# A change to a kernel

A Trainium2 kernel in raw Bass. Each change is traced through the code before it is run; then its result is given, and at the end why.

## The inputs

From the reference program:

~~~python
kernel_name = 'mk_xattn_seq_d2_seqx_r4_ddf4c1'
~~~

The reference program's inputs, by name, type and shape:

~~~text
x: float32 [4, 512, 256]
ctx_768: float32 [4, 1601, 192]
L0_xattn_Wq1: float32 [256, 1024]
L0_xattn_Wk1: float32 [256, 1024]
L0_xattn_Wv1: float32 [256, 1024]
L0_xattn_Wo1: float32 [1024, 256]
L0_xattn_bo1: float32 [256]
L0_xattn_Wq2: float32 [256, 1024]
L0_xattn_Wk2: float32 [192, 1024]
L0_xattn_Wv2: float32 [192, 1024]
L0_xattn_Wo2: float32 [1024, 256]
L0_xattn_bo2: float32 [256]
L0_xattn_Wp: float32 [256, 2048]
L0_xattn_bp: float32 [2048]
L0_xattn_Wf: float32 [1024, 256]
L0_xattn_bf: float32 [256]
L0_xattn_g1: float32 [256]
L0_xattn_b1: float32 [256]
L0_xattn_g2: float32 [256]
L0_xattn_b2: float32 [256]
L0_xattn_g3: float32 [256]
L0_xattn_b3: float32 [256]
L1_xattn_sq_w: float32 [256, 256]
L1_xattn_sk_w: float32 [256, 256]
L1_xattn_sv_w: float32 [256, 256]
L1_xattn_so_w: float32 [256, 256]
L1_xattn_so_b: float32 [256]
L1_xattn_cq_w: float32 [256, 256]
L1_xattn_ck_w: float32 [192, 256]
L1_xattn_cv_w: float32 [192, 256]
L1_xattn_co_w: float32 [256, 256]
L1_xattn_co_b: float32 [256]
L1_xattn_n1_g: float32 [256]
L1_xattn_n1_b: float32 [256]
L1_xattn_n2_g: float32 [256]
L1_xattn_n2_b: float32 [256]
L1_xattn_n3_g: float32 [256]
L1_xattn_n3_b: float32 [256]
L1_xattn_n4_g: float32 [256]
L1_xattn_n4_b: float32 [256]
L1_xattn_f1_w1: float32 [256, 1024]
L1_xattn_f1_b1: float32 [1024]
L1_xattn_f1_w2: float32 [1024, 256]
L1_xattn_f1_b2: float32 [256]
L1_xattn_f2_w1: float32 [256, 1024]
L1_xattn_f2_b1: float32 [1024]
L1_xattn_f2_w2: float32 [1024, 256]
L1_xattn_f2_b2: float32 [256]
~~~

## The kernel

This version passes the check below. Parts that the changes do not touch are left out, as marked.

~~~python
from contextlib import ExitStack
import concourse.bass as bass
from concourse import mybir
F32 = mybir.dt.float32
F32R = mybir.dt.float32r
ALU = mybir.AluOpType
ACT = mybir.ActivationFunctionType
AX = mybir.AxisListType
P = 128
B = 4
NQ = 512
DIM = 256
KT = DIM // P
CTX = 192
CROWS = 2 * P
CREST = CTX - P
SC = 1601
SCP = SC + 1
HEADS = 16
FF = 1024
FT = FF // P
EPS = 1e-5
BANK = 512
class Attention:
    def __init__(self, name, layer, keys, cross):
        self.name, self.layer, self.keys, self.cross = name, layer, keys, cross
        self.dh = 64 if layer == 0 else 16
# ... lines 28 to 31 left out
        self.NG = B * self.groups_b
        self.kp = keys + keys % 2
        self.NC = -(-keys // P)
        self.NCP = -(-self.NC // 2)
        self.U = self.NCP * self.G
        self.scale = self.dh ** -0.5
        self.NB = -(-keys // BANK)
        self.blk = keys if self.NB == 1 else 402
        self.block_at = [0] if self.NB == 1 else [0, 400, 800, keys - 402]
        self.rows = self.inner // self.groups_b
    def chunk_rows(self, c):
        return min(P, self.keys - c * P)
    def pair(self, cp):
        return [c for c in (2 * cp, 2 * cp + 1) if c < self.NC]
SELF0 = Attention("self0", 0, NQ, False)
CROSS0 = Attention("cross0", 0, SC, True)
SELF1 = Attention("self1", 1, NQ, False)
CROSS1 = Attention("cross1", 1, SC, True)
VECTORS = [("L0_xattn_bo1", 2), ("L0_xattn_bo2", 2), ("L0_xattn_bp", 16), ("L0_xattn_bf", 2),
           ("L0_xattn_g1", 2), ("L0_xattn_b1", 2), ("L0_xattn_g2", 2), ("L0_xattn_b2", 2),
           ("L0_xattn_g3", 2), ("L0_xattn_b3", 2), ("L1_xattn_so_b", 2), ("L1_xattn_co_b", 2),
           ("L1_xattn_n1_g", 2), ("L1_xattn_n1_b", 2), ("L1_xattn_n2_g", 2), ("L1_xattn_n2_b", 2),
           ("L1_xattn_n3_g", 2), ("L1_xattn_n3_b", 2), ("L1_xattn_n4_g", 2), ("L1_xattn_n4_b", 2),
           ("L1_xattn_f1_b1", 8), ("L1_xattn_f1_b2", 2), ("L1_xattn_f2_b1", 8), ("L1_xattn_f2_b2", 2)]
VEC_AT, _n = {}, 0
for _name, _w in VECTORS:
    VEC_AT[_name] = _n
    _n += _w
NVEC = _n
def words(ap):
    return ap.bitcast(F32) if ap.dtype == F32R else ap
class Program:
    def __init__(self, nc, ins, out, keep):
        self.nc, self.ins, self.out, self.keep = nc, ins, out, keep
        self.phase_sems, self.old_sems, self.handles, self.old_handles = ExitStack(), ExitStack(), [], []
        def dram(name, shape, dt):
            return nc.dram_tensor(name, shape, dt, kind="Internal").ap()
        self.x = dram("x_scratch", [B, P, KT, NQ], F32)
        self.q, self.k, self.v, self.o = {}, {}, {}, {}
        for a in (SELF0, CROSS0, SELF1, CROSS1):
            self.q[a.name] = [dram(f"q_{p}_{a.name}", [a.NG, a.rows, NQ], F32) for p in ("hi", "lo")]
            self.k[a.name] = [dram(f"k_{p}_{a.name}", [a.NG, a.rows, a.kp], F32) for p in ("hi", "lo")]
            self.v[a.name] = dram(f"v_{a.name}", [a.NG, P, a.NC, P], F32)
            self.o[a.name] = [dram(f"o_{p}_{a.name}", [a.NG, P, NQ], F32) for p in ("hi", "lo")]
        self.vec = self.sbuf("vectors", [P, NVEC], F32)
        self.ones = self.sbuf("ones", [P, P], F32)
        self.mean_ones = self.sbuf("mean_ones", [P, P], F32)
        self.ident = self.sbuf("ident", [P, P], F32)
        self.den_pick = self.sbuf("den_pick", [P, 4], F32)
    def sbuf(self, name, shape, dt):
        return self.keep.enter_context(self.nc.sbuf_tensor(name, shape, dt))
    def sem(self, name):
        handle = self.phase_sems.enter_context(self.nc.semaphore(name))
        self.handles.append(handle)
        return handle
    def start_phase(self):
        self.old_sems.close()
        self.old_sems, self.old_handles = self.phase_sems, self.handles
        self.phase_sems, self.handles = ExitStack(), []
    def clear_old(self, pool):
        for handle in self.old_handles:
            pool.sem_clear(handle)
    def vcol(self, name, t):
        at = VEC_AT[name] + t
        return self.vec[:, at:at + 1]
def setup_phase(pr):
    nc = pr.nc
    pr.start_phase()
    vec_loaded, const_step = pr.sem("vec_loaded"), pr.sem("const_step")
    with ExitStack() as st:
        block = st.enter_context(nc.Block())
        @block.sync
        def _(sp):
            sp.dma_start(pr.vec[:], pr.ins["vec"]).then_inc(vec_loaded, 16)
            sp.wait_ge(vec_loaded, 16)
        @block.gpsimd
        def _(pool):
            nc.gpsimd.memset(pr.ones[:], 1.0)
            nc.gpsimd.memset(pr.mean_ones[:], 1.0 / DIM)
            nc.gpsimd.memset(pr.ident[:], 0.0).then_inc(const_step, 1)
            nc.gpsimd.memset(pr.den_pick[:], 0.0).then_inc(const_step, 1)
            pool.wait_ge(const_step, 2)
            nc.gpsimd.affine_select(out=pr.ident[:], in_=pr.ident[:], compare_op=ALU.not_equal, fill=1.0,
                                    base=0, pattern=[[-1, P]], channel_multiplier=1).then_inc(const_step, 1)
            nc.gpsimd.affine_select(out=pr.den_pick[:], in_=pr.den_pick[:], compare_op=ALU.not_equal, fill=1.0,
                                    base=-16, pattern=[[-32, 4]], channel_multiplier=1).then_inc(const_step, 1)
            pool.wait_ge(const_step, 4)
def project_phase(pr, name, after=None, ff=None, attn=None, x_in=None, x_out=None):
    nc = pr.nc
# ... lines 121 to 124 left out
    cross = a is not None and a.cross
# ... lines 126 to 129 left out
    NV = a.NC if attn else 0
    AHEAD = {("mean", 0), ("var", 0), ("scale", 0), ("shift", 0), ("after", 0), ("after", 1), ("residual", 0)}
# ... lines 132 to 135 left out
    vs = [("v", ch) for ch in range(NV)]
# ... lines 137 to 159 left out
    def d_tiles(kind):
        return {"mean": 1, "var": 1, "q": 1, "k": 1, "out": 1, "gate": int(geglu)}.get(kind, 0)
    def a_tiles(kind):
        return {"gate": 1, "v": vhalf}.get(kind, 0)
    PRE = 2
    ND, NA = sum(d_tiles(k) for k, _ in order), sum(a_tiles(k) for k, _ in order)
    GR = 2 if geglu else 3
    NAB = 2 if after else 4
    NSPLIT = qt * (1 + len(kcols))
    SPL = 4
    VPL = 4 if cross and ff else 2
# ... lines 171 to 173 left out
    def ln_no(ln, b):
        return b * n_ln + ln
    def last_ln():
        return n_ln - 1
    def sem(what):
        return pr.sem(f"{name}_{what}")
    w_raw = [sem(f"w_raw{s}") for s in range(5 + bool(ff) + geglu)]
# ... lines 181 to 185 left out
    HALVES = [slice(0, NQ // 2), slice(NQ // 2, NQ)]
    centred = sem("centred")
    squared, inverted, rooted, scaled = sem("squared"), sem("inverted"), sem("rooted"), sem("scaled")
# ... lines 189 to 193 left out
    with ExitStack() as st:
        def sb(what, shape, dt=F32):
            return st.enter_context(nc.sbuf_tensor(f"{name}_{what}", shape, dt))
        weights = []
        def weight(which, p, t, n):
            pair = [sb(f"{which}_{h}", [p, t, n], F32R) for h in ("hi", "lo")]
            weights.append((which, pair[0], pair[1], p, t, n))
            return pair
# ... lines 202 to 230 left out
        ps = st.enter_context(nc.psum_tensor(f"{name}_ps", [P, 8, BANK], F32))
        pieces, split_by = [], {}
        for which, hi, lo, p, t, n in weights:
# ... lines 234 to 250 left out
        NR = len(rooms)
        def raw_piece(i):
            p, t, n = pieces[i][3:6]
            return rooms[i % NR][0:p, 0:t * n].rearrange("p (t n) -> p t n", t=t)
        block = st.enter_context(nc.Block())
        def product3(out, w, wsl, y, ysl, kts):
            n = 0
            for kt in range(kts):
                for wi, yi in ((0, 0), (0, 1), (1, 0)):
                    last = nc.tensor.matmul(out, w[wi][(slice(None), kt) + wsl], y[yi][(slice(None), kt) + ysl],
                                            start=(n == 0), stop=(n == 3 * kts - 1))
                    n += 1
            return last
        def product5(out, x_, xsl, y, ysl):
            pairs = [(x_[0][:, 0], y[0][:, 0]), (x_[0][:, 0], y[1][:, 0]), (x_[1][:, 0], y[0][:, 0]),
                     (x_[0][:, 1], y[0][:, 1])]
            rest = (x_[0], y[1]) if x_ is not c else (x_[1], y[0])
            pairs.append(tuple(t[:, 1] for t in rest))
            for n, (p_, r_) in enumerate(pairs):
                last = nc.tensor.matmul(out, p_[:, xsl], r_[:, ysl], start=(n == 0), stop=(n == 4))
            return last
        def d_count(b, d):
            return PRE + b * ND + d if b is not None else d
        def k_place(m):
            c0, w = kcols[m % len(kcols)]
            return m // len(kcols), c0, w
        @block.sync
        def _(sp):
            def load_x(b):
                sp.dma_start(x_from[:], x_in[bass.ds(b, 1)].rearrange("b p t n -> (b p) t n")).then_inc(x_loaded, 16)
            def load_o(b):
                for h in range(2):
                    sp.dma_start(words(o[h][:]), pr.o[after[0].name][h][bass.ds(b * ko, ko)]
                                 .rearrange("g p n -> p g n")).then_inc(o_loaded, 16)
            def load_context(b):
                sp.dma_start(ctx_raw[:], pr.ins["ctx"][bass.ds(b, 1)].rearrange("b p t s -> (b p) t s"))\
                    .then_inc(ctx_loaded, 16)
            def rows_of(scr, b, m, c0, w):
                flat = scr.rearrange("(b g) r s -> b (g r) s", b=B)
                return flat[bass.ds(b, 1), m * P:(m + 1) * P, c0:c0 + w].rearrange("b r s -> (b r) s")
            def store_split(b, step, d, scr, m, c0, w):
                n = split_no[step]
                sp.wait_ge(d_read, 1 + d_count(b, d) + 1)
                for part, src in zip(scr, (sp_hi, sp_lo)):
                    sp.dma_start(rows_of(part, b, m, c0, w), words(src[:, n % SPL, 0:w]))\
                        .then_inc(split_stored[n % SPL], 16)
# ... lines 297 to 357 left out
        def _(pool):
            pr.clear_old(pool)
            if attn and a.layer == 1:
                pad = v_sb[:].rearrange("p s (h m) -> p (s h) m", m=32)
                nc.gpsimd.memset(pad[:, :, 16:32], 0.0).then_inc(pad_done, 1)
                pool.wait_ge(pad_done, 1)
                nc.gpsimd.memset(pad[:, :, 16:17], 1.0).then_inc(pad_done, 1)
# ... lines 365 to 369 left out
                def d_bank():
                    if b is not None:
                        pe.wait_ge(d_read, 1 + d_count(b, max(d - 3, 0)))
                    return ps[:, d % 4, :]
                def a_bank():
                    pe.wait_ge(a_read, 1 + b * NA + max(ac - NAB + 1, 0))
                    return ps[:, 4 + ac % NAB, :]
                def statistic(src):
                    out = d_bank()
                    for kt in range(KT):
                        last = nc.tensor.matmul(out, pr.mean_ones[:], src[:, kt, :],
                                                start=(kt == 0), stop=(kt == KT - 1))
                    last.then_inc(d_tile, 1)
# ... lines 383 to 458 left out
                def u_round(m):
                    if geglu:
                        act.wait_ge(d_read, 1 + d_count(b, m + 1))
                    else:
                        act.wait_ge(a_read, 1 + b * NA + m + 1)
                    nc.scalar.copy(u[0][:, m, :], uf[:, m % GR, :]).then_inc(u_hi, 1)
# ... lines 465 to 534 left out
                def tile_here():
                    dve.wait_ge(d_tile, d_count(b, d) + 1)
                    return ps[:, d % 4, :]
                def u_low(m):
                    dve.wait_ge(u_hi, b * FT + m + 1)
                    nc.vector.tensor_tensor(u[1][:, m, :], uf[:, m % GR, :], u[0][:, m, :].bitcast(F32),
                                            ALU.subtract).then_inc(u_lo, 1)
# ... lines 542 to 627 left out
def attend_phase(pr, name, a):
    nc = pr.nc
    pr.start_phase()
    G, M, NC, NCP, U, NG, KP, NB, S = a.G, a.M, a.NC, a.NCP, a.U, a.NG, a.kp, a.NB, a.keys
    wide = a.layer == 0
    SLOTS = 3 if a.cross else 4
    RC = SLOTS
    IH = 4 * NB
    NI = IH * G
    NLOAD = 4 if wide else 8
    NLOAD2 = (3 if wide else 1) + (NC * P > S)
    PIECE = P
    E = NC * G
    MXB, SCB = (3, 3) if a.cross else (4, 2)
    assert SLOTS * NI % MXB == 0 and SLOTS * E % SCB == 0
    def chunk_step(cp, h, k):
        return 2 * G * cp + len(a.pair(cp)) * h + k
    def items_until(u):
        return min(NI, -(-(u + 1) * NI // (U - 1)))
    row_at = [min(U - 1, next(u for u in range(U) if items_until(u) >= (h + 1) * IH) + 1) for h in range(G)]
    row_at[G - 1] = U
    def value_at(j):
        return j // 2 * G + G + 1 + j % 2 * (G // 2)
    RAW_AT = value_at(NC - 1) + 1
    MERGE_AT = U + 1
    DEN_AT = U + 3 if wide else RAW_AT + 2
    DEN_COPY_AT = SPREAD_AT = INVERT_AT = DEN_AT + 1
    if wide and NCP > 2:
        RECIP_AT = [DEN_AT + 2 + k for k in range(4)]
        DIVIDE_AT = RECIP_AT[3] + 1
    elif wide:
        RECIP_AT, DIVIDE_AT = [DEN_AT + 2, DEN_AT + 4, DEN_AT + 4, DEN_AT + 5], DEN_AT + 5
    else:
        DIVIDE_AT = DEN_AT + 2
    HIGH_AT = DIVIDE_AT + 1
    LOW_AT = HIGH_AT + 1
    PEEL = max(2, LOW_AT // U)
    assert LOW_AT < (PEEL + 1) * U
    DEN_BACK, DEN_U = DEN_AT // U, DEN_AT % U
# ... lines 667 to 670 left out
    def sem(what):
        return pr.sem(f"{name}_{what}")
    loaded = [sem(f"loaded{r}") for r in range(SLOTS)]
    loaded2 = [sem(f"loaded_second{r}") for r in range(SLOTS)]
    zeros_set, first_zeros, ones_set = sem("zeros_set"), sem("first_zeros"), sem("ones_set")
    item_done, item_read, max_done = sem("item_done"), sem("item_read"), sem("max_done")
    row_done, row_copied = sem("row_done"), sem("row_copied")
    st_done, exp_done, pv_done, pv_copied = sem("st_done"), sem("exp_done"), sem("pv_done"), sem("pv_copied")
    pool_sum, dve_sum, merged = sem("pool_sum"), sem("dve_sum"), sem("merged")
    den_done, den_copied, inverted, divided = sem("den_done"), sem("den_copied"), sem("inverted"), sem("divided")
    spread = sem("spread")
    aux_read = den_copied if wide else divided
    o_hi_done, o_lo_done = sem("o_hi_done"), sem("o_lo_done")
    o_stored = [sem(f"o_stored{s}") for s in range(SLOTS)]
    with ExitStack() as st:
        def sb(what, shape, dt=F32):
            return st.enter_context(nc.sbuf_tensor(f"{name}_{what}", shape, dt))
        MR = 64 if wide else 96
        ROWS = 65 if wide else P
        kst = [sb(f"k_stack{r}", [P, G, KP], F32R) for r in range(SLOTS)]
        qst = [sb(f"q_stack{r}", [P, G, NQ], F32R) for r in range(SLOTS)]
# ... lines 692 to 694 left out
        prob = sb("prob", [P, RC, G, 2, BANK])
        blk_max = sb("blk_max", [P, SLOTS, G, 4, NB])
        row_max = sb("row_max", [P, SLOTS, G, 4, 1]) if NB > 1 else blk_max
# ... lines 698 to 701 left out
            den = sb("den", [P, SLOTS, NQ])
        else:
            inv_cols = sb("inv_cols", [P, SLOTS, 4 * G])
        o_full = sb("o_full", [P, SLOTS, NQ])
        o_hi, o_lo = sb("o_hi", [P, SLOTS, NQ], F32R), sb("o_lo", [P, SLOTS, NQ], F32R)
        mx = st.enter_context(nc.psum_tensor(f"{name}_mx", [P, MXB, BANK], F32))
        sc = st.enter_context(nc.psum_tensor(f"{name}_sc", [P, SCB, BANK], F32))
        pv = st.enter_context(nc.psum_tensor(f"{name}_pv", [P, BANK], F32))
        aux = st.enter_context(nc.psum_tensor(f"{name}_aux", [P, BANK], F32))
        block = st.enter_context(nc.Block())
        def prob_of(c, cp, h):
            return prob[:, (c * NCP + cp) % RC, h]
        def groups(eng, body, end):
            for i in range(PEEL):
                body(i // SLOTS, i % SLOTS, i)
            rounds = (NG - PEEL - end) // SLOTS
            with eng.Fori(0, rounds, 1) as q:
                for c in range(PEEL, PEEL + SLOTS):
                    body(q, c, None)
            for i in range(PEEL + SLOTS * rounds, NG):
                body(i // SLOTS, i % SLOTS, i)
        def late(u, at):
            return at // U if at % U == u else 0
        def exists(n, back):
            return n is None or n >= back
        def drain(steps):
            todo = [(g * U + at, g, step) for at, step in steps for g in range(NG - PEEL, NG)
                    if g * U + at >= NG * U]
            for _, g, step in sorted(todo, key=lambda x: x[0]):
                step(g // SLOTS, g % SLOTS)
        @block.sync
        def _(sp):
            def load(q, c):
                r, one = c % SLOTS, bass.ds(SLOTS * q + c, 1)
                k_hi, k_lo = (t[one].rearrange("g (h r) s -> r (g h) s", h=G) for t in pr.k[a.name])
                q_hi, q_lo = (t[one].rearrange("g (h r) s -> r (g h) s", h=G) for t in pr.q[a.name])
                if wide:
                    moves = [(kst[r][0:64], k_hi), (kst[r][64:128], k_lo), (qst[r][0:64], q_hi),
                             (qst[r][64:128], q_hi), (k2[r][0:64], k_hi), (q2[r][0:64], q_lo)]
                else:
                    moves = [(kst[r][16 * n:16 * n + 16], (k_hi, k_lo)[n % 2]) for n in range(4)]
                    moves += [(qst[r][16 * n:16 * n + 16], (q_hi, q_lo)[n // 2]) for n in range(4)]
                vs = pr.v[a.name][one].rearrange("g p c m -> (g p) c m")
                full = S // P
                moves.append((v[r][:, 0:full, :], vs[:, 0:full, :]))
                if full < NC:
                    rows = a.chunk_rows(full)
                    moves.append((v[r][0:rows, full:NC, :], vs[0:rows, full:NC, :]))
                assert len(moves) == NLOAD + NLOAD2
                for m, (dst, src) in enumerate(moves):
                    sp.dma_start(words(dst), src).then_inc(loaded[r] if m < NLOAD else loaded2[r], 16)
            def store(q, c):
                r, i = c % SLOTS, SLOTS * q + c
                sp.wait_ge(o_lo_done, i + 1)
                for dst, src in zip(pr.o[a.name], (o_hi, o_lo)):
                    sp.dma_start(dst[bass.ds(i, 1)].rearrange("i p n -> (i p) n"), words(src[:, r, :]))\
                        .then_inc(o_stored[r], 16)
            def main(q, c, n):
                if n != 0:
                    sp.wait_ge(pv_done, (SLOTS * q + c) * NC)
                if n is None or n + SLOTS - 1 < NG:
                    load(q, c + SLOTS - 1)
                if exists(n, LOW_AT // U):
                    store(q, c - LOW_AT // U)
            for stored in o_stored:
                sp.sem_inc(stored, 1)
            for g in range(SLOTS - 1):
                load(0, g)
            groups(sp, main, SLOTS - 1)
            for g in range(NG - LOW_AT // U, NG):
                store(g // SLOTS, g % SLOTS)
            for r in range(SLOTS):
                sp.wait_ge(o_stored[r], 1 + 32 * len(range(r, NG, SLOTS)))
        @block.gpsimd
        def _(pool):
            pr.clear_old(pool)
            for r in range(SLOTS):
                if not wide and r == 0:
                    pool.wait_ge(first_zeros, 2)
                elif not wide:
                    nc.gpsimd.memset(kst[r][64:P].bitcast(F32), 0.0).then_inc(zeros_set, 1)
                    nc.gpsimd.memset(qst[r][64:P].bitcast(F32), 0.0).then_inc(zeros_set, 1)
                    pool.wait_ge(zeros_set, 2 * r)
                nc.gpsimd.memset(k2[r][MR:MR + 1].bitcast(F32), 1.0).then_inc(ones_set, 1)
                pool.wait_ge(ones_set, r + 1)
            def main(q, c, n):
                i = SLOTS * q + c
                for m, (cp, h) in enumerate(pool_sums):
                    pool.wait_ge(exp_done, i * E + chunk_step(cp, h + 1, 0))
                    if cp == 1:
                        if n != 0:
                            pool.wait_ge(merged, (i - 1) * G + h + 1)
                        other = prob_of(c, 0, h)
                    else:
                        pool.wait_ge(pool_sum, i * len(pool_sums) + m - G + 1)
                        other = prob_sum[:, h]
                    nc.gpsimd.tensor_tensor(prob_sum[:, h], prob_of(c, cp, h), other, ALU.add)\
                        .then_inc(pool_sum, 1)
                    if NCP == 2:
                        pool.wait_ge(pool_sum, i * len(pool_sums) + m + 1)
                        if n != 0:
                            pool.wait_ge(den_done, i)
                        nc.gpsimd.tensor_tensor(chunk_sum[:, h, :], prob_sum[:, h, 0, :], prob_sum[:, h, 1, :],
                                                ALU.add).then_inc(merged, 1)
            if wide:
                groups(pool, main, 1)
        @block.tensor
        def _(pe):
            def item(q, c, n, m):
                r, i = c % SLOTS, SLOTS * q + c
                if m == 0:
                    pe.wait_ge(loaded[r], 16 * NLOAD * (q + c // SLOTS + 1))
                rows = P if wide else 96
                h, t, at = m // IH, m % IH // NB, a.block_at[m % NB]
                if not (n == 0 and m < MXB):
                    pe.wait_ge(item_read, i * NI + m - MXB + 1)
                nc.tensor.matmul(mx[:, (c * NI + m) % MXB, 0:a.blk], qst[r][0:rows, h, t * P:(t + 1) * P],
                                 kst[r][0:rows, h, at:at + a.blk], start=True, stop=True)\
                    .then_inc(item_done, 1)
            def row(q, c, h, n, dens):
                r, i = c % SLOTS, SLOTS * q + c
                if NB > 1:
                    pe.wait_ge(max_done, i * G + h + 1)
                else:
                    pe.wait_ge(item_read, i * NI + (h + 1) * IH)
                if not (n == 0 and h == 0):
                    pe.wait_ge(row_copied, i * G + h)
                if not (isinstance(dens, int) and dens <= 0):
                    pe.wait_ge(aux_read, dens)
                for t in range(4):
                    last = nc.tensor.transpose(aux[0:1, t * P:(t + 1) * P], row_max[:, r, h, t], pr.ident[:])
                last.then_inc(row_done, 1)
            def scores(q, c, u, k, n):
                r, cp, h = c % SLOTS, u // G, u % G
                ch, e = 2 * cp + k, chunk_step(cp, h, k)
                rows, k0 = a.chunk_rows(ch), ch * P
                if not (n == 0 and e < SCB):
                    pe.wait_ge(exp_done, (SLOTS * q + c) * E + e - SCB + 1)
                out = sc[0:rows, (c * E + e) % SCB, :]
                if wide:
                    nc.tensor.matmul(out, kst[r][:, h, k0:k0 + rows], qst[r][:, h, :], start=True, stop=False)
                nc.tensor.matmul(out, k2[r][0:ROWS, h, k0:k0 + rows], q2[r][0:ROWS, h, :],
                                 start=not wide, stop=True).then_inc(st_done, 1)
            def values(q, c, j):
                r, i, cp = c % SLOTS, SLOTS * q + c, j // 2
                pe.wait_ge(exp_done, i * E + min(NC, 2 * cp + 2) * G)
                if j == 0 and not (isinstance(i, int) and i == 0):
                    pe.wait_ge(pv_copied, i)
                rows = a.chunk_rows(j)
                for h in range(G):
                    last = nc.tensor.matmul(pv[h * M:(h + 1) * M, :], v[r][0:rows, j, h * M:(h + 1) * M],
                                            prob_of(c, cp, h)[0:rows, j % 2, :],
                                            start=(j == 0), stop=(j == NC - 1))
                last.then_inc(pv_done, 1)
            def denominators(q, c, rows_before):
                r, i = c % SLOTS, SLOTS * q + c
# ... lines 858 to 866 left out
                else:
                    pe.wait_ge(pv_copied, i + 1)
                    for t in range(4):
                        last = nc.tensor.matmul(aux[:, t * G:(t + 1) * G], o_full[:, r, t * P:(t + 1) * P],
                                                pr.den_pick[:], start=True, stop=True)
                last.then_inc(den_done, 1)
            def spread_inverses(q, c):
                r = c % SLOTS
                pe.wait_ge(inverted, SLOTS * q + c + 1)
                for t in range(4):
                    for h in range(G):
                        of_rows = inv_cols[:, r, t * G + h:t * G + h + 1].to_broadcast([P, M])
                        last = nc.tensor.matmul(aux[h * M:(h + 1) * M, t * P:(t + 1) * P], of_rows, pr.ident[:],
                                                start=True, stop=True)
                last.then_inc(spread, 1)
            def main(q, c, n):
                i, ahead, done = SLOTS * q + c, n != NG - 1, 0
# ... lines 884 to 891 left out
                    def next_item():
                        if todo:
                            item(q, c + 1, None, todo.pop(0))
# ... lines 895 to 927 left out
        def _(act):
            def row_copy(q, c, h):
                r, i = c % SLOTS, SLOTS * q + c
                act.wait_ge(row_done, i * G + h + 1)
                nc.scalar.activation(q2[r][MR:MR + 1, h, :], aux[0:1, :], ACT.Copy, scale=-1.0)\
                    .then_inc(row_copied, 1)
            def exps(q, c, u, known):
                i, cp, h = SLOTS * q + c, u // G, u % G
                back, cpb = -((cp - RC) // NCP), (cp - RC) % NCP
                if exists(known, back):
                    act.wait_ge(pv_done, (i - back) * NC + min(NC, 2 * cpb + 2))
                    if wide:
                        unit = (max(cpb, 1), h)
                        if unit in pool_sums:
                            act.wait_ge(pool_sum, (i - back) * len(pool_sums) + pool_sums.index(unit) + 1)
                        else:
                            act.wait_ge(dve_sum, (i - back) * len(dve_sums) + dve_sums.index(unit) + 1)
                for k, ch in enumerate(a.pair(cp)):
                    rows, e = a.chunk_rows(ch), chunk_step(cp, h, k)
                    act.wait_ge(st_done, i * E + e + 1)
                    nc.scalar.activation(prob_of(c, cp, h)[0:rows, k, :], sc[0:rows, (c * E + e) % SCB, :],
                                         ACT.Exp, scale=a.scale).then_inc(exp_done, 1)
            def raw_copy(q, c):
                i = SLOTS * q + c
                act.wait_ge(pv_done, (i + 1) * NC)
                nc.scalar.copy(o_full[:, c % SLOTS, :], pv[:]).then_inc(pv_copied, 1)
            def den_copy(q, c):
                i = SLOTS * q + c
                act.wait_ge(den_done, i + 1)
                nc.scalar.copy(den[:, c % SLOTS, :], aux[:]).then_inc(den_copied, 1)
            def high_part(q, c):
                i = SLOTS * q + c
                act.wait_ge(divided, i + 1)
                if not (isinstance(i, int) and i < SLOTS):
                    act.wait_ge(o_stored[c % SLOTS], 1 + 32 * (q + c // SLOTS))
                nc.scalar.copy(o_hi[:, c % SLOTS, :], o_full[:, c % SLOTS, :]).then_inc(o_hi_done, 1)
            steps = [(RAW_AT, raw_copy)] + [(DEN_COPY_AT, den_copy)] * wide + [(HIGH_AT, high_part)]
            def main(q, c, n):
                for u in range(U):
                    for at, step in steps:
                        if late(u, at) and exists(n, late(u, at)):
                            step(q, c - late(u, at))
                    exps(q, c, u, n)
                    if u == 0:
                        row_copy(q, c, G - 1)
                    if n != NG - 1:
                        for h in range(G):
                            if row_at[h] == u:
                                row_copy(q, c + 1, h)
            for h in range(G - 1):
                row_copy(0, 0, h)
            groups(act, main, 1)
            drain(steps)
        @block.vector
        def _(dve):
            def items(q, c, done, until):
                r, i = c % SLOTS, SLOTS * q + c
                for n in range(done, until):
                    h, t, nb = n // IH, n % IH // NB, n % NB
                    dve.wait_ge(item_done, i * NI + n + 1)
                    nc.vector.reduce_max(blk_max[:, r, h, t, nb:nb + 1], mx[:, (c * NI + n) % MXB, 0:a.blk], AX.X)\
                        .then_inc(item_read, 1)
                    if NB > 1 and n % IH == IH - 1:
                        dve.wait_ge(item_read, i * NI + n + 1)
                        nc.vector.reduce_max(row_max[:, r, h, :, 0], blk_max[:, r, h], AX.X)\
                            .then_inc(max_done, 1)
            def last_sums(q, c):
                i = SLOTS * q + c
                for n, (cp, h) in enumerate(dve_sums):
                    rows = a.chunk_rows(2 * cp)
                    dve.wait_ge(exp_done, i * E + chunk_step(cp, h + 1, 0))
                    dve.wait_ge(pool_sum, i * len(pool_sums) + len(pool_sums) - G + h + 1)
                    nc.vector.tensor_tensor(prob_sum[0:rows, h, 0, :], prob_sum[0:rows, h, 0, :],
                                            prob_of(c, cp, h)[0:rows, 0, :], ALU.add).then_inc(dve_sum, 1)
            def merge(q, c):
                i = SLOTS * q + c
                if not (isinstance(i, int) and i == 0):
                    dve.wait_ge(den_done, i)
                for h in range(G):
                    dve.wait_ge(pool_sum, i * len(pool_sums) + len(pool_sums) - G + h + 1)
                    dve.wait_ge(dve_sum, i * len(dve_sums) + h + 1)
                    nc.vector.tensor_tensor(chunk_sum[:, h, :], prob_sum[:, h, 0, :], prob_sum[:, h, 1, :],
                                            ALU.add).then_inc(merged, 1)
            def invert(q, c, k):
                dve.wait_ge(den_copied, SLOTS * q + c + 1)
                piece = den[:, c % SLOTS, k * PIECE:(k + 1) * PIECE]
                nc.vector.reciprocal(piece, piece).then_inc(inverted, 1)
            def invert_columns(q, c):
                dve.wait_ge(den_done, SLOTS * q + c + 1)
                nc.vector.reciprocal(inv_cols[:, c % SLOTS, :], aux[:, 0:4 * G]).then_inc(inverted, 1)
            def divide(q, c):
                i = SLOTS * q + c
                if wide:
                    dve.wait_ge(inverted, 4 * (i + 1))
                    inv = den[:, c % SLOTS, :]
                else:
                    dve.wait_ge(spread, i + 1)
                    inv = aux[:]
                dve.wait_ge(pv_copied, i + 1)
                nc.vector.tensor_tensor(o_full[:, c % SLOTS, :], o_full[:, c % SLOTS, :], inv, ALU.mult)\
                    .then_inc(divided, 1)
            def low_part(q, c):
                i = SLOTS * q + c
                dve.wait_ge(o_hi_done, i + 1)
                if not (isinstance(i, int) and i < SLOTS):
                    dve.wait_ge(o_stored[c % SLOTS], 1 + 32 * (q + c // SLOTS))
                nc.vector.tensor_tensor(o_lo[:, c % SLOTS, :], o_full[:, c % SLOTS, :],
                                        o_hi[:, c % SLOTS, :].bitcast(F32), ALU.subtract).then_inc(o_lo_done, 1)
            steps = [(U, last_sums), (MERGE_AT, merge)] * bool(dve_sums)
            if wide:
                steps += [(at, lambda q, c, k=k: invert(q, c, k)) for k, at in enumerate(RECIP_AT)]
            else:
                steps += [(INVERT_AT, invert_columns)]
            steps += [(DIVIDE_AT, divide), (LOW_AT, low_part)]
            def main(q, c, n):
                done = 0
                for u in range(U):
                    extra = [(step, late(u, at)) for at, step in steps if late(u, at) and exists(n, late(u, at))]
                    until = items_until(u)
                    if not wide and extra and extra[0][0] is not low_part:
                        step, back = extra.pop(0)
                        step(q, c - back)
                    while extra or (done < until and n != NG - 1):
                        if done < until and n != NG - 1:
                            items(q, c + 1, done, done + 1)
                            done += 1
                        if extra:
                            step, back = extra.pop(0)
                            step(q, c - back)
            if not wide:
                for t in (kst[0], qst[0]):
                    nc.vector.memset(t[64:P].bitcast(F32), 0.0).then_inc(first_zeros, 1)
            items(0, 0, 0, NI)
            groups(dve, main, 1)
            drain(steps)
def build(nc, ins, out):
    with ExitStack() as keep:
        pr = Program(nc, ins, out, keep)
        w0, w1 = "L0_xattn_", "L1_xattn_"
        setup_phase(pr)
        project_phase(pr, "p0", x_in=ins["x"],
                      attn=(SELF0, w0 + "g1", w0 + "b1", w0 + "Wq1", w0 + "Wk1", w0 + "Wv1"))
        attend_phase(pr, "a0", SELF0)
        project_phase(pr, "p1", x_in=ins["x"], x_out=pr.x, after=(SELF0, w0 + "Wo1", w0 + "bo1"),
                      attn=(CROSS0, w0 + "g2", w0 + "b2", w0 + "Wq2", w0 + "Wk2", w0 + "Wv2"))
        attend_phase(pr, "a1", CROSS0)
        project_phase(pr, "p2", x_in=pr.x, x_out=pr.x, after=(CROSS0, w0 + "Wo2", w0 + "bo2"),
                      ff=("geglu", w0 + "g3", w0 + "b3", w0 + "Wp", w0 + "bp", w0 + "Wf", w0 + "bf"),
                      attn=(SELF1, w1 + "n1_g", w1 + "n1_b", w1 + "sq_w", w1 + "sk_w", w1 + "sv_w"))
        attend_phase(pr, "a2", SELF1)
        project_phase(pr, "p3", x_in=pr.x, x_out=pr.x, after=(SELF1, w1 + "so_w", w1 + "so_b"),
                      ff=("gelu", w1 + "n2_g", w1 + "n2_b", w1 + "f1_w1", w1 + "f1_b1", w1 + "f1_w2", w1 + "f1_b2"),
                      attn=(CROSS1, w1 + "n3_g", w1 + "n3_b", w1 + "cq_w", w1 + "ck_w", w1 + "cv_w"))
        attend_phase(pr, "a3", CROSS1)
        project_phase(pr, "p4", x_in=pr.x, x_out=out, after=(CROSS1, w1 + "co_w", w1 + "co_b"),
                      ff=("gelu", w1 + "n4_g", w1 + "n4_b", w1 + "f2_w1", w1 + "f2_b1", w1 + "f2_w2", w1 + "f2_b2"))
_WEIGHTS = (["L0_xattn_" + w for w in ("Wq1", "Wk1", "Wv1", "Wo1", "Wq2", "Wk2", "Wv2", "Wo2", "Wp", "Wf")]
            + ["L1_xattn_" + w for w in ("sq_w", "sk_w", "sv_w", "so_w", "cq_w", "ck_w", "cv_w", "co_w",
                                         "f1_w1", "f1_w2", "f2_w1", "f2_w2")])
def kernel(**inputs):
    import numpy as _np
    import concourse.bacc as _bacc
    from concourse import mybir as _mybir
    from concourse.bass_utils import run_bass_kernel_spmd as _run
    arr = {k: _np.asarray(v) for k, v in inputs.items()}
    def feature_major(t, p):
        return _np.ascontiguousarray(t.reshape(B, t.shape[1], -1, p).transpose(0, 3, 2, 1))
    arrays = {"x": feature_major(arr["x"], P)}
    twice = _np.r_[0:CTX, P:CTX]
    ctx = _np.zeros((B, SCP, CROWS), arr["ctx_768"].dtype)
    ctx[:, :SC] = arr["ctx_768"][:, :, twice]
    arrays["ctx"] = feature_major(ctx, P)
    arrays["vec"] = _np.ascontiguousarray(
        _np.concatenate([arr[n].reshape(w, P) for n, w in VECTORS]).T)
    for n in _WEIGHTS:
        w = arr[n]
        if n in ("L1_xattn_so_w", "L1_xattn_co_w"):
            wide = _np.zeros((HEADS, 32, DIM), w.dtype)
            wide[:, :16] = w.reshape(HEADS, 16, DIM)
            w = wide.reshape(HEADS * 32, DIM)
        if w.shape[0] == CTX:
            w = w[twice]
        arrays[n] = _np.ascontiguousarray(w)
    nc = _bacc.Bacc("TRN2", target_bir_lowering=False, num_devices=1)
    ins = {n: nc.dram_tensor(n + "_in", t.shape, _mybir.dt.from_np(t.dtype), kind="ExternalInput").ap()
           for n, t in arrays.items()}
    out = nc.dram_tensor("out_x", (B, P, KT, NQ), F32, kind="ExternalOutput").ap()
# ... lines 1115 to 1119 left out
~~~

## The check

Each version is built for the chip and then run in the instruction-level simulator with its race detector on. The run must end, and the outputs must be finite and agree with the reference within bounds. A version can fail by a data race, a semaphore race, a deadlock, NaN or inf, wrong values, a read of memory that it has not written, or a refusal by the build. The simulator fills memory that was never written with NaN and refuses most reads of bytes that still belong to an earlier tile.

## Change 1, to the kernel above

~~~diff
--- before.py
+++ after.py
@@ -73,6 +73,8 @@
             self.k[a.name] = [dram(f"k_{p}_{a.name}", [a.NG, a.rows, a.kp], F32) for p in ("hi", "lo")]
             self.v[a.name] = dram(f"v_{a.name}", [a.NG, P, a.NC, P], F32)
             self.o[a.name] = [dram(f"o_{p}_{a.name}", [a.NG, P, NQ], F32) for p in ("hi", "lo")]
+        self.maxima = [dram(f"maxima{n}", [P, 32], F32) for n in range(2)]
+        self.inverse = [dram(f"inverse{n}", [4, NQ], F32) for n in range(2)]
         self.vec = self.sbuf("vectors", [P, NVEC], F32)
         self.ones = self.sbuf("ones", [P, P], F32)
         self.mean_ones = self.sbuf("mean_ones", [P, P], F32)
@@ -1060,6 +1062,288 @@
             items(0, 0, 0, NI)
             groups(dve, main, 1)
             drain(steps)
+def attend_narrow(pr, name, a):
+    nc = pr.nc
+    pr.start_phase()
+    NC, KP, S, NB, NG = a.NC, a.kp, a.keys, a.NB, a.NG
+    SLOTS = 3 if a.cross else 4
+    RC = 4
+    PAIRS = 2 * 4 * NB
+    NI = 2 * PAIRS
+    E = 4 * NC
+    MXB, SCB = 4, 3
+    LEAD = 4 if a.cross else 5
+    OS = 3
+    T = NG * NC
+    HALF = NQ // 2
+    LAST = a.chunk_rows(NC - 1)
+    NV = 1 + (LAST < P)
+    BACK = 1 if a.cross else 2
+    INVERT_AT = NC + 4 if a.cross else 2 * NC
+    HIGH_AT = NC + 10 if a.cross else 3 * NC
+    def pairs_by(tau):
+        return min(NG * PAIRS, -(-PAIRS * (NC + LEAD + tau + 1) // NC))
+    def sem(what):
+        return pr.sem(f"{name}_{what}")
+    loaded = [sem(f"loaded{s}") for s in range(SLOTS)]
+    v_loaded = [sem(f"v_loaded{s}") for s in range(SLOTS)]
+    fill_set, minus_set, filled, pad_set = sem("fill_set"), sem("minus_set"), sem("filled"), sem("pad_set")
+    item_done, item_read, max_done, turned = sem("item_done"), sem("item_read"), sem("max_done"), sem("turned")
+    max_stored, row_loaded = sem("max_stored"), sem("row_loaded")
+    st_done, exp_done, pv_done, pv_copied = sem("st_done"), sem("exp_done"), sem("pv_done"), sem("pv_copied")
+    den_loaded, inverted, inv_stored = sem("den_loaded"), sem("inverted"), sem("inv_stored")
+    inv_loaded, divided = sem("inv_loaded"), sem("divided")
+    o_hi_done, o_lo_done = sem("o_hi_done"), sem("o_lo_done")
+    o_stored = [sem(f"o_stored{s}") for s in range(OS)]
+    with ExitStack() as st:
+        def sb(what, shape, dt=F32):
+            return st.enter_context(nc.sbuf_tensor(f"{name}_{what}", shape, dt))
+        kst = [sb(f"k_stack{s}", [P, 2, KP], F32R) for s in range(SLOTS)]
+        qst = [sb(f"q_stack{s}", [P, 2, NQ], F32R) for s in range(SLOTS)]
+        v = [sb(f"v{s}", [P, NC, P]) for s in range(SLOTS)]
+        prob = sb("prob", [P, RC, 4, BANK])
+        blk_max = sb("blk_max", [P, 2, 16, NB]) if NB > 1 else None
+        row_max = sb("row_max", [P, 2, 32])
+        row_turned = sb("row_turned", [P, 2, 32])
+        o_full = sb("o_full", [P, OS, NQ])
+        den, inv = sb("den", [P, OS, 16]), sb("inv", [P, OS, NQ])
+        o_hi, o_lo = sb("o_hi", [P, OS, NQ], F32R), sb("o_lo", [P, OS, NQ], F32R)
+        mx = st.enter_context(nc.psum_tensor(f"{name}_mx", [P, MXB, BANK], F32))
+        sc = st.enter_context(nc.psum_tensor(f"{name}_sc", [P, SCB, BANK], F32))
+        pv = st.enter_context(nc.psum_tensor(f"{name}_pv", [P, BANK], F32))
+        block = st.enter_context(nc.Block())
+        fill = prob[0:32].rearrange("p c h n -> p (c h n)")[:, 0:2 * KP].rearrange("p (j s) -> p j s", j=2)
+        def item_of(g):
+            i, m = divmod(g, NI)
+            j, m = divmod(m, NI // 2)
+            t, m = divmod(m, 2 * NB)
+            return i, j, t, m // 2, m % 2
+        @block.sync
+        def _(sp):
+            def load_kq(n):
+                s = n % SLOTS
+                if n >= SLOTS:
+                    sp.wait_ge(st_done, (n - SLOTS + 1) * E)
+                k_hi, k_lo = (t[n].rearrange("(j x) s -> x j s", j=2) for t in pr.k[a.name])
+                q_hi, q_lo = (t[n].rearrange("(j x) s -> x j s", j=2) for t in pr.q[a.name])
+                for part, (k_, q_) in enumerate(((k_hi, q_hi), (k_lo, q_hi), (k_hi, q_lo))):
+                    sp.dma_start(words(kst[s][part:P:4]), k_).then_inc(loaded[s], 16)
+                    sp.dma_start(words(qst[s][part:P:4]), q_).then_inc(loaded[s], 16)
+            def load_v(n):
+                s, vs, full = n % SLOTS, pr.v[a.name][n], NC - (LAST < P)
+                if n >= SLOTS:
+                    sp.wait_ge(pv_done, 2 * (n - SLOTS + 1) * NC)
+                sp.dma_start(v[s][:, 0:full, :], vs[:, 0:full, :]).then_inc(v_loaded[s], 16)
+                if full < NC:
+                    sp.dma_start(v[s][0:LAST, full:NC, :], vs[0:LAST, full:NC, :]).then_inc(v_loaded[s], 16)
+            def store_maxima(n):
+                sp.wait_ge(turned, n + 1)
+                if n >= 2:
+                    sp.wait_ge(row_loaded, 16 * (n - 1))
+                sp.dma_start(pr.maxima[n % 2], row_turned[:, n % 2, :]).then_inc(max_stored, 16)
+            def load_maxima(n):
+                sp.wait_ge(max_stored, 16 * (n + 1))
+                dst = qst[n % SLOTS][63:P:64].rearrange("p j (t b i) -> p (j t) b i", t=4, b=4)
+                src = pr.maxima[n % 2].rearrange("(b x c) i -> x c b i", x=4, c=8)
+                sp.dma_start(words(dst), src[0:2]).then_inc(row_loaded, 16)
+            def load_sums(n):
+                sp.wait_ge(pv_copied, n + 1)
+                sp.dma_start(den[:, n % OS, :], o_full[16:P:32, n % OS, :].rearrange("h (x i) -> h x i", x=32))\
+                    .then_inc(den_loaded, 16)
+            def store_inverses(n):
+                sp.wait_ge(inverted, n + 1)
+                if n >= 2:
+                    sp.wait_ge(inv_loaded, 16 * (n - 1))
+                sp.dma_start(pr.inverse[n % 2].rearrange("h (x i) -> (h x) i", x=32), den[:, n % OS, :])\
+                    .then_inc(inv_stored, 16)
+            def load_inverses(n):
+                sp.wait_ge(inv_stored, 16 * (n + 1))
+                if n >= OS:
+                    sp.wait_ge(divided, n - OS + 1)
+                sp.dma_start(inv[:, n % OS, :], pr.inverse[n % 2].rearrange("(h u) n -> h u n", u=1)
+                             .to_broadcast([4, 32, NQ])).then_inc(inv_loaded, 16)
+            def store(n):
+                sp.wait_ge(o_lo_done, n + 1)
+                for dst, src in zip(pr.o[a.name], (o_hi, o_lo)):
+                    sp.dma_start(dst[n], words(src[:, n % OS, :])).then_inc(o_stored[n % OS], 16)
+            def at(step, n):
+                if 0 <= n < NG:
+                    step(n)
+            for n in range(SLOTS - 1):
+                load_kq(n)
+                load_v(n)
+            store_maxima(0)
+            load_maxima(0)
+            for i in range(NG + BACK + 1):
+                if a.cross:
+                    if i:
+                        at(load_kq, i + SLOTS - 1)
+                    at(load_sums, i - 1)
+                    if i:
+                        at(load_v, i + SLOTS - 1)
+                    at(store_inverses, i - 1)
+                    at(load_inverses, i - 1)
+                    at(store_maxima, i + 1)
+                    at(load_maxima, i + 1)
+                    at(store, i - 1)
+                else:
+                    at(store_maxima, i + 1)
+                    at(store_inverses, i - 2)
+                    at(load_maxima, i + 1)
+                    at(load_inverses, i - 2)
+                    if i or SLOTS - 1 + i < SLOTS:
+                        at(load_kq, i + SLOTS - 1)
+                    at(load_sums, i - 1)
+                    if i or SLOTS - 1 + i < SLOTS:
+                        at(load_v, i + SLOTS - 1)
+                    at(store, i - 3)
+            if not a.cross:
+                store(NG - 1)
+            for s in range(OS):
+                sp.wait_ge(o_stored[s], 32 * len(range(s, NG, OS)))
+        @block.gpsimd
+        def _(pool):
+            pr.clear_old(pool)
+            nc.gpsimd.memset(fill, 0.0).then_inc(fill_set, 1)
+            pool.wait_ge(fill_set, 1)
+            nc.gpsimd.memset(fill[0:2], -1.0).then_inc(minus_set, 1)
+            nc.gpsimd.memset(row_max[:], 0.0).then_inc(pad_set, 1)
+            def divide(i):
+                pool.wait_ge(pv_copied, i + 1)
+                pool.wait_ge(inv_loaded, 16 * (i + 1))
+                nc.gpsimd.tensor_tensor(o_full[:, i % OS, :], o_full[:, i % OS, :], inv[:, i % OS, :], ALU.mult)\
+                    .then_inc(divided, 1)
+            def low_part(i):
+                pool.wait_ge(o_hi_done, i + 1)
+                nc.gpsimd.tensor_tensor(o_lo[:, i % OS, :], o_full[:, i % OS, :],
+                                        o_hi[:, i % OS, :].bitcast(F32), ALU.subtract).then_inc(o_lo_done, 1)
+            for i in range(NG):
+                divide(i)
+                low_part(i)
+        @block.tensor
+        def _(pe):
+            def maxima(p0, p1):
+                for g in range(2 * p0, 2 * p1):
+                    i, j, t, nb, r = item_of(g)
+                    if g % NI == 0:
+                        pe.wait_ge(loaded[i % SLOTS], 16 * 6 * (i // SLOTS + 1))
+                    if g == 0:
+                        pe.wait_ge(filled, 16 * 5 * SLOTS)
+                    if g >= MXB:
+                        pe.wait_ge(item_read, g - MXB + 1)
+                    rows, at = slice(64 * r, 64 * r + 63), a.block_at[nb]
+                    nc.tensor.matmul(mx[:, g % MXB, 0:a.blk], qst[i % SLOTS][rows, j, t * P:(t + 1) * P],
+                                     kst[i % SLOTS][rows, j, at:at + a.blk], start=True, stop=True)\
+                        .then_inc(item_done, 1)
+            def scores(i, ch, j):
+                if ch == 0 and j == 0:
+                    pe.wait_ge(row_loaded, 16 * (i + 1))
+                keys = a.chunk_rows(ch)
+                for r in range(2):
+                    e = i * E + 4 * ch + 2 * j + r
+                    if e >= SCB:
+                        pe.wait_ge(exp_done, e - SCB + 1)
+                    rows = slice(64 * r, 64 * r + 64)
+                    nc.tensor.matmul(sc[0:keys, e % SCB, :], kst[i % SLOTS][rows, j, ch * P:ch * P + keys],
+                                     qst[i % SLOTS][rows, j, :], start=True, stop=True).then_inc(st_done, 1)
+            def values(tau, half):
+                i, ch = divmod(tau, NC)
+                keys, cols = a.chunk_rows(ch), slice(half * HALF, (half + 1) * HALF)
+                if ch == 0 and half == 0:
+                    pe.wait_ge(v_loaded[i % SLOTS], 16 * NV * (i // SLOTS + 1))
+                    if i:
+                        pe.wait_ge(pv_copied, i)
+                if half == 0:
+                    pe.wait_ge(exp_done, 4 * (tau + 1))
+                for h in range(4):
+                    last = nc.tensor.matmul(pv[32 * h:32 * h + 32, cols], v[i % SLOTS][0:keys, ch, 32 * h:32 * h + 32],
+                                            prob[0:keys, tau % RC, h, cols],
+                                            start=(ch == 0 and half == 0), stop=(ch == NC - 1))
+                last.then_inc(pv_done, 1)
+            maxima(0, pairs_by(-1))
+            for tau in range(T):
+                i, ch = divmod(tau, NC)
+                p0, p1 = pairs_by(tau - 1), pairs_by(tau)
+                cut = p0 + (p1 - p0 + 1) // 2
+                scores(i, ch, 0)
+                maxima(p0, cut)
+                if tau:
+                    values(tau - 1, 0)
+                scores(i, ch, 1)
+                maxima(cut, p1)
+                if tau:
+                    values(tau - 1, 1)
+            values(T - 1, 0)
+            values(T - 1, 1)
+        @block.scalar
+        def _(act):
+            def fill_rows():
+                act.wait_ge(minus_set, 1)
+                for s in range(SLOTS):
+                    act.dma_start(words(kst[s][63:P:64]), fill[0:2]).then_inc(filled, 16)
+                    for r in range(2):
+                        zero = fill[2:17]
+                        act.dma_start(words(kst[s][64 * r + 3:64 * r + 60:4]), zero).then_inc(filled, 16)
+                        act.dma_start(words(qst[s][64 * r + 3:64 * r + 60:4]), zero[:, :, 0:NQ]).then_inc(filled, 16)
+                act.wait_ge(filled, 16 * 5 * SLOTS)
+            def raw_copy(i):
+                act.wait_ge(pv_done, 2 * (i + 1) * NC)
+                if i >= OS:
+                    act.wait_ge(o_lo_done, i - OS + 1)
+                nc.scalar.copy(o_full[:, i % OS, :], pv[:]).then_inc(pv_copied, 1)
+            def high_part(i):
+                act.wait_ge(divided, i + 1)
+                if i >= OS:
+                    act.wait_ge(o_stored[i % OS], 32 * (i // OS))
+                nc.scalar.copy(o_hi[:, i % OS, :], o_full[:, i % OS, :]).then_inc(o_hi_done, 1)
+            fill_rows()
+            for tau in range(T):
+                i, ch = divmod(tau, NC)
+                if ch == 1 and i:
+                    raw_copy(i - 1)
+                if tau >= HIGH_AT and (tau - HIGH_AT) % NC == 0:
+                    high_part((tau - HIGH_AT) // NC)
+                if tau >= RC:
+                    act.wait_ge(pv_done, 2 * (tau - RC + 1))
+                keys = a.chunk_rows(ch)
+                for m in range(4):
+                    e = 4 * tau + m
+                    act.wait_ge(st_done, e + 1)
+                    nc.scalar.activation(prob[0:keys, tau % RC, m, :], sc[0:keys, e % SCB, :],
+                                         ACT.Exp, scale=a.scale).then_inc(exp_done, 1)
+            raw_copy(NG - 1)
+            for i in range((T - 1 - HIGH_AT) // NC + 1, NG):
+                high_part(i)
+        @block.vector
+        def _(dve):
+            def turn(i):
+                dve.wait_ge(item_read, (i + 1) * NI)
+                if NB > 1:
+                    nc.vector.reduce_max(row_max[:, i % 2, 0:16], blk_max[:, i % 2], AX.X).then_inc(max_done, 1)
+                    dve.wait_ge(max_done, i + 1)
+                if i >= 2:
+                    dve.wait_ge(max_stored, 16 * (i - 1))
+                nc.vector.transpose(row_turned[:, i % 2, :], row_max[:, i % 2, :]).then_inc(turned, 1)
+            def invert(i):
+                dve.wait_ge(den_loaded, 16 * (i + 1))
+                nc.vector.reciprocal(den[:, i % OS, :], den[:, i % OS, :]).then_inc(inverted, 1)
+            def blocks(g0, g1):
+                for g in range(g0, g1):
+                    i, j, t, nb, r = item_of(g)
+                    c = 8 * r + 4 * j + t
+                    dst = blk_max[:, i % 2, c, nb:nb + 1] if NB > 1 else row_max[:, i % 2, c:c + 1]
+                    dve.wait_ge(item_done, g + 1)
+                    nc.vector.reduce_max(dst, mx[:, g % MXB, 0:a.blk], AX.X).then_inc(item_read, 1)
+                    if g % NI == NI - 1:
+                        turn(i)
+            dve.wait_ge(pad_set, 1)
+            blocks(0, 2 * pairs_by(-1))
+            for tau in range(T):
+                if tau >= INVERT_AT and (tau - INVERT_AT) % NC == 0:
+                    invert((tau - INVERT_AT) // NC)
+                blocks(2 * pairs_by(tau - 1), 2 * pairs_by(tau))
+            for i in range((T - 1 - INVERT_AT) // NC + 1, NG):
+                invert(i)
 def build(nc, ins, out):
     with ExitStack() as keep:
         pr = Program(nc, ins, out, keep)
@@ -1074,11 +1358,11 @@
         project_phase(pr, "p2", x_in=pr.x, x_out=pr.x, after=(CROSS0, w0 + "Wo2", w0 + "bo2"),
                       ff=("geglu", w0 + "g3", w0 + "b3", w0 + "Wp", w0 + "bp", w0 + "Wf", w0 + "bf"),
                       attn=(SELF1, w1 + "n1_g", w1 + "n1_b", w1 + "sq_w", w1 + "sk_w", w1 + "sv_w"))
-        attend_phase(pr, "a2", SELF1)
+        attend_narrow(pr, "a2", SELF1)
         project_phase(pr, "p3", x_in=pr.x, x_out=pr.x, after=(SELF1, w1 + "so_w", w1 + "so_b"),
                       ff=("gelu", w1 + "n2_g", w1 + "n2_b", w1 + "f1_w1", w1 + "f1_b1", w1 + "f1_w2", w1 + "f1_b2"),
                       attn=(CROSS1, w1 + "n3_g", w1 + "n3_b", w1 + "cq_w", w1 + "ck_w", w1 + "cv_w"))
-        attend_phase(pr, "a3", CROSS1)
+        attend_narrow(pr, "a3", CROSS1)
         project_phase(pr, "p4", x_in=pr.x, x_out=out, after=(CROSS1, w1 + "co_w", w1 + "co_b"),
                       ff=("gelu", w1 + "n4_g", w1 + "n4_b", w1 + "f2_w1", w1 + "f2_b1", w1 + "f2_w2", w1 + "f2_b2"))
 _WEIGHTS = (["L0_xattn_" + w for w in ("Wq1", "Wk1", "Wv1", "Wo1", "Wq2", "Wk2", "Wv2", "Wo2", "Wp", "Wf")]
~~~

### Trace

1. The diff, in order.
 - `Program.__init__`: DRAM scratch `maxima0/1` [128, 32] and `inverse0/1` [4, 512].
 - `attend_narrow`: a new phase for the layer-1 attentions. It has new semaphores (`loaded[s]`, `v_loaded[s]`, `row_loaded`, `max_stored`, `inv_loaded` and others), SBUF stacks `kst`, `qst`, `v`, a `prob` ring of 4, and PSUM `mx` 4 banks, `sc` 3, `pv` 1.
 - `build`: `a2` (SELF1) and `a3` (CROSS1) now call `attend_narrow`.

2. Constants. SELF1: keys 512, NC 4, NB 1, SLOTS 4, PAIRS 8, NI 16, E 16, LEAD 5. CROSS1: keys 1601, NC 13, NB 4, SLOTS 3, PAIRS 32, NI 64, E 52, LEAD 4, LAST 65. `values` treats four heads of 32 columns per group. With 16 heads and B = 4, NG is 16; the line that defines `groups_b` is left out, but `[a.NG, a.rows, ...]` with 64 rows fits. PSUM adds up to 8 banks, all of them.

3. Is the stack layout right? `kst[s][part:P:4]` puts row x of 32 at partition 4x + part, so x 0..15 fill 0..63 and x 16..31 fill 64..127. Parts 0, 1, 2 carry (k_hi,q_hi), (k_lo,q_hi), (k_hi,q_lo). The part-3 rows 3..59 and 67..123 are 15 rows each, matching `fill[2:17]`. Rows 63 and 127 of `kst` get -1.0 from `fill[0:2]`. The maxima matmuls use 63 rows, so row 63 of `qst` is not read before it is loaded. Every partition of a score operand has a writer, provided its load is issued.

4. Does `fill` alias `prob` safely? `act.wait_ge(filled, 16 * 5 * SLOTS)` comes before ACT's first exp: five DMAs per slot, 240 for cross and 320 for self. The -1 memset follows `pool.wait_ge(fill_set, 1)`, and ACT's DMAs follow `minus_set`. Ordered.

5. Turned maxima. The column is c = 8r + 4j + t. The 32x32 block transpose puts it at row 32b + c of `row_turned`. `load_maxima` splits rows as (b x c) with x = 4, c = 8; x = r and c = 4j + t land at query 128t + 32b + i. Both sides have shape [2, 8, 4, 32]. The Trainium skill's VectorE page gives exactly this blockwise transpose, so the indexing closes. Zero padding comes from `memset(row_max)` and is guarded by `pad_set`.

6. Reuse of `row_turned`: `dve.wait_ge(max_stored, 16 * (i - 1))` covers store i-2. Reuse of `pr.maxima[n % 2]`: `row_loaded >= 16 * (n - 1)` covers load n-2. Counts agree.

7. Can two `load_maxima` overlap on `row_loaded`? For self, `pairs_by(-1)` = ceil(8·9/4) = 18 pairs, over two rounds, so `turned` reaches 2 before `scores(0)`. SP then issues load 1 without a wait on load 0, and PE's `row_loaded >= 16` could formally be met by increments of both. The Trainium skill's DMA page says completion is not FIFO per issuing engine and warns against one semaphore for two in-flight DMAs. Between them SP waits for the whole of store 1 on the same queue, which in practice puts load 0 earlier but is no guarantee. This is a possible fault in a2. `inv_loaded` has a similar one-DMA overlap in the self variant. In cross, `high_part(i)` at (i+1)·13 + 10 precedes `raw_copy(i+1)` at (i+2)·13 + 1, which serializes it.

8. SP's loads for self. The prologue `for n in range(SLOTS - 1)` loads 0, 1, 2. At i = 0 the guard is `if i or SLOTS - 1 + i < SLOTS`: 3 < 4 is true, so group 3 is loaded. At i = 1, group 4 waits for `st_done >= 16`, the end of group 0's scores. The last is i = 12, group 15. Complete.

9. The same for cross, SLOTS = 3. The prologue loads 0 and 1. At i = 0 the code reads
 `if i: at(load_kq, i + SLOTS - 1)`
 and i is 0, so `load_kq(2)` is not called. At i = 1 the argument is 3, at i = 2 it is 4. Does any other line load group 2? `load_kq` is called only in the prologue and in the two branches, and the other branch is for `not a.cross`. Group 2 is never loaded; `load_v(2)` sits under the same guard and is missing too.

10. Consequence on PE. Group 2 starts at g = 128. `g % NI == 0` gives `pe.wait_ge(loaded[2], 16 * 6 * (0 + 1))`, i.e. 96. Increments to `loaded[2]` come from groups 2, 5, 8 and so on. Group 2's are absent, so the first possible ones are group 5's, at SP iteration i = 3.

11. Can SP reach i = 3? At i = 1 it performs `load_kq(3)` (needs `st_done >= 52`), the sums, v and inverse steps, then `store_maxima(2)`, which waits for `turned >= 3`. DVE's `turn(2)` needs `item_read >= 192`, all items of group 2. Those are behind PE's wait for `loaded[2]`. SP waits on DVE, DVE on PE, PE on SP: a closed cycle. Even past it, `load_kq(5)` waits for `st_done >= 156`, the scores of group 2.

12. Does PE really meet that wait? Group 2 begins at pair 64: 32·(13 + 4 + tau + 1)/13 first exceeds 64 at tau = 9, within group 0's scores. `maxima` blocks there in PE's in-order stream. Nothing skips it: `if g % NI == 0` holds for g = 128. `fill_rows` increments only `filled`, not `loaded[2]`.

13. Remaining places. `divide` and `low_part` run on GpSimd with SBUF operands only, so no PSUM rule is broken. `values` uses `start=(ch == 0 and half == 0)` for each h: each head writes its own 32-partition quadrant, and that start clears the quadrant's whole bank, so half 1 overwrites cleanly at ch 0. `raw_copy` frees `pv` through `pv_copied`. These close.

14. Weighing. The shared `row_loaded` and `inv_loaded` counts in a2 are possible semaphore races, dependent on how completions on one queue are ordered. The missing group-2 load in a3 is certain on every schedule: PE waits for 96 on a semaphore that stays at 0, and SP, DVE and the rest stop behind it. The forecast is a deadlock in the cross phase, with a semaphore race in a2 as the lesser alternative.

Verdict before the run: it deadlocks (chance of passing: 3 in 100).

### Result

The version failed with a semaphore race.

~~~text
SemaphoreRace: SP (I-13289) increments semaphore 171:a2_row_loaded from 16 to 32 and is not ordered after PE (I-13851)'s wait for it >= 16, which can be met by SP (I-13285) (incremented it to 16) and also by this update: on hardware the wait may pass after either.
~~~

## Trying a fix

Step 7 found it: PE's wait for 16 is `scores(0)`; the 16-to-32 update is `load_maxima(1)`, unordered after `load_maxima(0)`. Each load must follow its predecessor's completion, `inv_loaded` likewise. Also mended: step 9's missing group, and `store(NG - 1)`, which repeats a2's last `at(store, i - 3)`.

~~~diff
--- before.py
+++ after.py
@@ -1144,4 +1144,6 @@
             def load_maxima(n):
                 sp.wait_ge(max_stored, 16 * (n + 1))
+                if n:
+                    sp.wait_ge(row_loaded, 16 * n)
                 dst = qst[n % SLOTS][63:P:64].rearrange("p j (t b i) -> p (j t) b i", t=4, b=4)
                 src = pr.maxima[n % 2].rearrange("(b x c) i -> x c b i", x=4, c=8)
@@ -1159,4 +1161,6 @@
             def load_inverses(n):
                 sp.wait_ge(inv_stored, 16 * (n + 1))
+                if n:
+                    sp.wait_ge(inv_loaded, 16 * n)
                 if n >= OS:
                     sp.wait_ge(divided, n - OS + 1)
@@ -1177,9 +1181,7 @@
             for i in range(NG + BACK + 1):
                 if a.cross:
-                    if i:
-                        at(load_kq, i + SLOTS - 1)
+                    at(load_kq, i + SLOTS - 1)
                     at(load_sums, i - 1)
-                    if i:
-                        at(load_v, i + SLOTS - 1)
+                    at(load_v, i + SLOTS - 1)
                     at(store_inverses, i - 1)
                     at(load_inverses, i - 1)
@@ -1198,6 +1200,4 @@
                         at(load_v, i + SLOTS - 1)
                     at(store, i - 3)
-            if not a.cross:
-                store(NG - 1)
             for s in range(OS):
                 sp.wait_ge(o_stored[s], 32 * len(range(s, NG, OS)))
~~~

Each row or inverse load is now issued only after its predecessors have landed, so no later increment can stand in for a missing one. The new waits need only DMAs already issued, so they close no cycle. Group 2 loads into an unused slot, and every group is stored once. The remaining risk is a fault in a3, which the first run never reached, or in the numerics; passing looks likely. Chance of passing: 80 in 100.

The patched version stopped with an error in the simulator.

~~~text
RuntimeError: I-13990: start=False matmul into a2_pv outside an open accumulation group in that PSUM bank (none started, already stopped, or the data belongs to another group): missing start=True?
~~~

### A second try, on top of the first

The run got past the first race and shows another fault that it hid, in the numerics of `pv`. `values` accumulates both column halves of each head in one bank, and opens one group for them: `start=(ch == 0 and half == 0)`. But `stop=(ch == NC - 1)` is true in both halves. At chunk 3 of a2, `values(3, 0)` closes the group, and `values(3, 1)` then adds with `start=False` to a closed group. Half 1 of the earlier chunks was accepted, so the missing start is not the fault. A second start would clear half 0's written-bits in that quadrant, so the repair here is to end the shared group at its last matmul: the last chunk and half 1. The same line serves a3. Step 13 looked only at the start.

~~~diff
--- before.py
+++ after.py
@@ -1259,5 +1259,6 @@
                     last = nc.tensor.matmul(pv[32 * h:32 * h + 32, cols], v[i % SLOTS][0:keys, ch, 32 * h:32 * h + 32],
                                             prob[0:keys, tau % RC, h, cols],
-                                            start=(ch == 0 and half == 0), stop=(ch == NC - 1))
+                                            start=(ch == 0 and half == 0),
+                                            stop=(ch == NC - 1 and half == 1))
                 last.then_inc(pv_done, 1)
             maxima(0, pairs_by(-1))
~~~

Each head's quadrant now has one group from half 0 of chunk 0 to half 1 of the last chunk, and `raw_copy` reads `pv` only after `2 * (i + 1) * NC` increments, so after the stop. The flag changes no sum and no count. The risk is a check that wants a stop on half 0's own columns, or a later fault in a2 or a3, which has not run yet. Chance of passing: 80 in 100.

The patched version passed the check.

The run confirms that the patched version, not run on a chip, passes. It tested no hunk of the first try alone. The new waits cure the `row_loaded` race in a2; in a3 both repeat existing order. "Each load must follow its predecessor's completion" is too strong: following the wait also does. The second try's "in the numerics of `pv`" and "closes the group" do not hold for the chip: the stop flag has no effect on trn2, so the sums are the same with either flag and that edit only satisfies the simulator.

## Why change 1 failed

A later update that could meet a wait must be ordered after that wait, or after the increments that the wait counted. The message names an update, `load_maxima(1)`'s, that was ordered after neither. Before, `row_copy` moved the maxima without a DMA, and `values` made one full-width product per head and chunk.

The simulator's second rule, for the matmuls of `values` here: `start=False` needs an open group in its PSUM bank.

The Trainium skill's DMA page warns against sharing a semaphore between two DMAs in flight, yet the strongly ordered increments it describes may let store 1 prove load 0 landed. Harm on a chip is unclear.

The trace in hindsight. Step 7 found the true pair and its arithmetic, but called it only "possible" because the intervening store "in practice puts load 0 earlier". The waits that SP makes between the two loads are on `turned` and `max_stored`. For the race detector neither orders load 1's increment after PE's wait or after load 0's increment, and that was enough.

Step 14 then ranked the a3 deadlock first, though `build` calls `attend_narrow(pr, "a2", SELF1)` before a3, so the a2 fault is met first.

Step 6 closed with "Counts agree", yet `sp.wait_ge(row_loaded, 16 * (n - 1))` at n = 2 waits for 16 with load 1 also outstanding, so its count does not identify load 0.

Step 13 judged `values` by its start flag and the clearing of the bank, and passed over `stop=(ch == NC - 1)`, which is true in both halves. No step noticed that a2's loop already reaches `store(15)` at i = 18, before the separate `store(NG - 1)`.

The deadlock of steps 9 to 12 follows from the printed `if i:` guard and was never met in a run. Step 11 puts SP's stop too late, though. PE blocks at tau = 9 with only 38 score products issued, so the wait of `load_kq(3)` for `st_done >= 52` is never met and SP does not reach `store_maxima(2)`. The cycle needs only SP and PE. In the patched version `at(load_kq, i + SLOTS - 1)` and `at(load_v, i + SLOTS - 1)` are unconditional.

To carry over. Where a new phase lets successive DMAs increment one semaphore, check that each increment is ordered after every wait it could also meet or after the increments which that wait counts, and treat a gap as a failure in the earliest phase that has it. Where two column halves share one accumulation group, check the stop flag as closely as the start.
